# A change to a kernel

A Trainium2 kernel in raw Bass. Each change is traced through the code before it is run; then its result is given, and at the end why.

## The inputs

From the reference program:

~~~python
kernel_name = 'mk_gnn_resnorm_d4_gnn_r8_aa80c3'
~~~

The reference program's inputs, by name, type and shape:

~~~text
x: float32 [256, 768]
src: int32 [4352]
dst: int32 [4352]
edge_type_3: int32 [4352]
edge_type_34: int32 [4352]
L0_gnn_query_embs: float32 [8, 64, 768]
L0_gnn_W_rel1: float32 [3, 768, 768]
L0_gnn_W_root1: float32 [768, 768]
L0_gnn_b1: float32 [768]
L0_gnn_W_rel2: float32 [3, 768, 768]
L0_gnn_W_root2: float32 [768, 768]
L0_gnn_b2: float32 [768]
L0_gnn_Wg: float32 [768, 1536]
L0_gnn_bg: float32 [768]
L0_gnn_Wq: float32 [768, 1536]
L0_gnn_bq: float32 [768]
L1_gnn_W: float32 [768, 768]
L1_gnn_b: float32 [768]
L2_gnn_W1: float32 [3, 768, 768]
L2_gnn_q1: float32 [768, 4]
L2_gnn_k1: float32 [768, 4]
L2_gnn_b1: float32 [768]
L2_gnn_W2: float32 [3, 768, 768]
L2_gnn_q2: float32 [768, 1]
L2_gnn_k2: float32 [768, 1]
L2_gnn_b2: float32 [768]
L3_gnn_W_rel: float32 [34, 768, 768]
L3_gnn_W_root: float32 [768, 768]
L3_gnn_b_rgcn: float32 [768]
L3_gnn_W_gcn: float32 [768, 768]
L3_gnn_b_gcn: float32 [768]
~~~

## The kernel

This version passes the check below. Parts that the changes do not touch are left out, as marked.

~~~python
from contextlib import ExitStack
from itertools import product
import concourse.bass as bass
from concourse import mybir
P = 128
F32 = mybir.dt.float32
F32R = mybir.dt.float32r
BF16 = mybir.dt.bfloat16
I32 = mybir.dt.int32
ALU = mybir.AluOpType
ACT = mybir.ActivationFunctionType
AX = mybir.AxisListType
NODES, FEAT, EDGES = 256, 768, 4352
NT = NODES // P
KC = FEAT // P
EC = EDGES // P
HALF = FEAT // 2
# ... lines 18 to 33 left out
R3, R34 = 3, 34
HEADS1 = 4
SLOPE, MASKED = 0.2, 1e30
CAP = 2 * P
THIRD = FEAT // 3
# ... lines 39 to 42 left out
def build(nc, A):
    with ExitStack() as ctx:
        def sb(name, shape, dt=F32):
            return ctx.enter_context(nc.sbuf_tensor(name, shape, dt))
        def sem(name):
            return ctx.enter_context(nc.semaphore(name))
        PS = ctx.enter_context(nc.psum_tensor("PS", [P, 8, 512], F32))
        at_w = (nc.sbuf_base + 63) // 64 * 64
        W = [sb(f"W{i}", [P, KC, FEAT]) for i in range(2)]
        WR = [nc.alloc_sbuf_tensor_at(f"WR{i}", [P, KC, FEAT], F32R, offset=at_w + i * KC * FEAT * 4) for i in range(2)]
        xN, xT = sb("xN", [P, NT, FEAT]), sb("xT", [P, KC, NODES])
        xTR = nc.alloc_sbuf_tensor_at("xTR", [P, KC, NODES], F32R, offset=at_w + (2 * KC + NT) * FEAT * 4)
        at_h = (nc.sbuf_base + 63) // 64 * 64
# ... lines 56 to 62 stand in the diff
        ctx.enter_context(nc.sbuf_tensor("stretch", [P, 111 * 256], F32))
        def put(name, shape, dt, at):
            return nc.alloc_sbuf_tensor_at(name, shape, dt, offset=base + int(at * 1024))
        MT = [put(f"MT{i}", [P, KC, NODES], F32, 6 * i) for i in range(2)]
        CNT = put("CNT", [P, R3, NT, NODES], F32, 12)
        NRM = put("NRM", [P, R3, NT, NODES], F32, 18)
        arena = put("arena", [P, 14848], F32, 41)
        selmem = put("selmem", [P, 3072], F32, 99)
        ident, ones = sb("ident", [P, P]), sb("ones", [P, P])
        iota1, iotab = sb("iota1", [P, NODES]), sb("iotab", [P, NODES], BF16)
        relid = sb("relid", [P, R34])
        keys = sb("keys", [P, 4, EC], I32)
# ... lines 75 to 81 stand in the diff
        sd, rstd = sb("sd", [P, NT]), sb("rstd", [P, NT])
        eps = sb("eps", [P, 1])
        dinv = sb("dinv", [P, NT])
        nmax, first_exp = sb("nmax", [P, 8]), sb("first_exp", [P, 1])
        zsum, zinv = sb("zsum", [P, 8]), sb("zinv", [P, 8])
        def view(t, at, n, dt=F32):
            v = t[:, at:at + n]
            return v if dt == F32 else v.bitcast(dt)
        QH = [put(f"QH{h}", [P, UNITS, GATE_B, THIRD], F32R, 24 + 24 * h) for h in range(2)]
        SIGS, SIGP = (view(arena, 7936 + 1024 * i, 1024) for i in range(2))
        PRD = [view(arena, 9984 + 1024 * i, 1024) for i in range(2)] + [put(f"PRD{i}", [P, 1024], F32, 92 + 4 * i)[:] for i in (2, 3)]
        PRDP = [put(f"PRDP{i}", [P, 1024], F32, 4 * i)[:] for i in range(2)]
        QD = [view(arena, 12032 + 1024 * i, 1024) for i in range(2)]
        qiT, tanhT = put("qiT", [P, KC, NODES], F32, 100)[:], MT[0][:]
# ... lines 96 to 99 left out
            return PS[:, bank:bank + 3, :].rearrange("p b n -> p (b n)").rearrange("p (t q f) -> p t q f", t=NT, q=3)
        def query_rows(part, t, j, h):
            return QH[h][HQ * part:HQ * part + HQ, 3 * t:3 * t + 3].rearrange("p q (c j) f -> p j c q f", j=2)[:, j]
        def query_sums(t, j, h):
            return tiles3(3 * t)[QLEN * j + HQ * h:QLEN * j + HQ * h + HQ]
        def node_rows(part, b):
            return QH[0][64 + BN * part:64 + BN * part + BN, :, b, :].rearrange("p (t q) f -> p t q f", t=NT)
        E = [put(f"E{i}", [P, EC, NODES], BF16, 72 + 17 * i)[:] for i in range(2)]
        WL = [[put(f"WL{x}{b}", [P, KC, 2, P], F32R, 72 + 12 * b + 6 * i) for b in range(2)] for i, x in enumerate(("hi", "lo"))]
        def third_turned(Wm, q):
# ... lines 110 to 115 stand in the diff
        WT = [[put(f"WT{x}{b}", [P, KC, THIRD], F32R, 12 + 12 * b + 6 * i) for b in range(2)] for i, x in enumerate(("hi", "lo"))]
        PT = [view(arena, 12288 + 768 * i, 768).rearrange("p (c n) -> p c n", c=R3 * NT) for i in range(2)]
        SEL = put("SEL", [P, QUADS, P], F32R, 96)
        RED = view(selmem, 11 * 256, 256).rearrange("p (i m) -> p i m", i=QUADS)
        CN = view(selmem, 0, 1536).rearrange("p (t c) -> p t c", t=NT)
        NM = view(selmem, 1536, 1536).rearrange("p (t c) -> p t c", t=NT)
        OH = view(arena, 7936, 1156).rearrange("p (r c) -> p r c", r=R34)
        RUN = view(arena, 9092, 1156)
        KEEP = view(arena, 10248, 1156)
        OHB = view(arena, 11404, 578, BF16).rearrange("p (r c) -> p r c", r=R34)
        PRES, INCL, SLOT1 = (hN[0:R34, 0, 256 * i:256 * i + 256] for i in range(3))
        SLOTB = hN[0:R34, 1, 0:128].bitcast(BF16)
        WS = [[put(f"W{x}{q}", [P, KC, HALF], F32R, 41 + 18 * q + 9 * i) for q in range(3)] for i, x in enumerate(("hi", "lo"))]
        MS = [[put(f"M{x}{b}", [P, KC, NODES], F32R, (95 if b else 0) + 6 * i) for b in range(2)] for i, x in enumerate(("hi", "lo"))]
        XS = [nc.alloc_sbuf_tensor_at(f"X{x}", [P, NT, FEAT], F32R, offset=at_h + 6144 * i) for i, x in enumerate(("hi", "lo"))]
        BB = put("BB", [P, NT * NODES], F32R, 12)
        CT = [put(f"CT{j}", [P, NODES], F32R, 14 + j) for j in range(2)]
        YS = [[put(f"Y{x}{b}", [P, HALF], F32R, 16 + 3 * b + 1.5 * i) for b in range(2)] for i, x in enumerate(("hi", "lo"))]
# ... lines 134 to 141 left out
        KS = sb("KS", [P, 2 * R34, 2])
        t34f = sb("t34f", [P, 3, EC])
        offs = sb("offs", [P, R34])
        UT = sb("UT", [P, P])
        pidx1, onesb = sb("pidx1", [P, 1]), sb("onesb", [P, 1], BF16)
        bad, flag = sb("bad", [P, 2]), sb("flag", [P, 1], I32)
        rcs, rcm = sb("rcs", [P, 2, 2]), sb("rcm", [P, 2])
# ... lines 149 to 153 left out
        keys_in, x_in, bg_in, small_in, out_done = (sem(n) for n in ("keys_in", "x_in", "bg_in", "small_in", "out_done"))
# ... lines 155 to 179 left out
        h_turned, hN_ready = sem("h_turned"), sem("hN_ready")
        var_ready, sd_ready, ln_done, x_turned, xT_ready = (sem(n) for n in ("var_ready", "sd_ready", "ln_done", "x_turned", "xT_ready"))
        gcn_scaled, gcn_sum = sem("gcn_scaled"), sem("gcn_sum")
        cn_turned, cn_copied, cn_ready = sem("cn_turned"), sem("cn_copied"), sem("cn_ready")
        rows_done, xT_dve, hT_act, hT_dve, evicted = (sem(n) for n in ("rows_done", "xT_dve", "hT_act", "hT_dve", "evicted"))
        wl_hi, wl_ready, wl_used = sem("wl_hi"), sem("wl_ready"), sem("wl_used")
        hs_hi, hs_ready, mt_hi = sem("hs_hi"), sem("hs_ready"), sem("mt_hi")
        wt_hi, wt_ready, wt_used, ts_ready = sem("wt_hi"), sem("wt_ready"), sem("wt_used"), sem("ts_ready")
        xr_copied, xr_turned, xrT_copied = sem("xr_copied"), sem("xr_turned"), sem("xrT_copied")
        qk_done, qk_copied, qkn_done, qkn_copied = sem("qk_done"), sem("qk_copied"), sem("qkn_done"), sem("qkn_copied")
# ... lines 190 to 198 stand in the diff
                             "flag_ready"))
        tab_out, slots_in, rel_in, relt_ready = (sem(n) for n in ("tab_out", "slots_in", "rel_in", "relt_ready"))
        rows_looked, slot_found, place_ready, sort_done = (sem(n) for n in ("rows_looked", "slot_found", "place_ready", "sort_done"))
        xs_hi, xs_ready, oh_ready, b_done, bb_ready, c_done, rc_max, rc_ready = (
            sem(n) for n in ("xs_hi", "xs_ready", "oh_ready", "b_done", "bb_ready", "c_done", "rc_max", "rc_ready"))
        msum_done, ms_hi, ms_ready, w_hi, w_lo, y_done, y_hi, y_ready, scat_done, ct_ready = (
            sem(n) for n in ("msum_done", "ms_hi", "ms_ready", "w_hi", "w_lo", "y_done", "y_hi", "y_ready", "scat_done", "ct_ready"))
        turned = lambda a: a.rearrange("(t p) n -> p t n", t=KC)
        WgT, WqT = A["WgT"], A["WqT"]
        gate_w = [WgT[0:FEAT], WqT[0:FEAT], WqT[FEAT:]]
        stream = [WgT[FEAT:], A["W_root1"]] + [A["W_rel1"][r] for r in range(R3)] + gate_w
        stream += [A["W_root2"]] + [A["W_rel2"][r] for r in range(R3)] + gate_w
        stream += [A["L1_W"]] + [A["W1"][r] for r in range(R3)] + [A["W2"][r] for r in range(R3)] + [A["L3_root"]]
# ... lines 212 to 215 left out
        def _(sp):
            for i, n in enumerate(("src", "dst", "t3", "t34")):
                sp.dma_start(keys[:, i, :], A[n].rearrange("(p c) -> p c", c=EC)).then_inc(keys_in, 16)
            def queries(g, u, h):
                for j in range(4):
                    sp.dma_start(QD[h][HQ * j:HQ * j + HQ, :], A["qU"][u, HQ * h:HQ * h + HQ]).then_inc(qd_in[h], 16)
            for m, w in enumerate(stream):
# ... lines 223 to 237 left out
                if m < 2:
                    sp.dma_start(qT[m][:], turned(A["qT"])[:, :, m * NODES:(m + 1) * NODES]).then_inc(q_in[m], 16)
# ... lines 240 to 244 left out
                if m == 0:
                    for q in range(3):
                        cols = slice(q * THIRD, (q + 1) * THIRD)
                        sp.dma_start(W[0][:, :, cols], turned(w)[:, :, cols]).then_inc(w_in[0] if q == 2 else first_in[q], 16)
                else:
                    sp.dma_start(W[m % 2][:], turned(w)).then_inc(w_in[m % 2], 16)
            for n in range(2 * R34):
# ... lines 252 to 258 left out
                sp.dma_start(W[(FIRST34 + r) % 2][:, :, cols], turned(A["L3_rel"][r])[:, :, cols]).then_inc(rel_w_in[r % 2][q], 16)
            m = FIRST34 + R34
            sp.wait_ge(w_lo, 2 * R34 - 2)
            sp.dma_start(W[m % 2][:], turned(A["L3_gcn"])).then_inc(w_in[m % 2], 16)
            for t in range(NT):
                sp.wait_ge(ln_done, 2 * 3 + t + 1)
                sp.dma_start(A["out"][t * P:(t + 1) * P, :], xN[:, t, :]).then_inc(out_done, 16)
            sp.wait_ge(out_done, 16 * NT)
        @block.gpsimd
        def _(pool):
            steps = [0]
            def then(ins):
                steps[0] += 1
                ins.then_inc(pool_step, 1)
                pool.wait_ge(pool_step, steps[0])
# ... lines 274 to 276 left out
            pool.dma_start(biasN[:, 5, :], A["bg"].partition_broadcast(P)).then_inc(bg_in, 16)
# ... lines 278 to 294 left out
            pool.dma_start(xN[:], A["x"].rearrange("(t p) f -> p t f", p=P)).then_inc(x_in, 16)
            pool.dma_start(xT[:], turned(A["xT"])).then_inc(x_in, 16)
            def third_lo_first(w):
                part = third_turned(WR[(1 + w // 3) % 2], w % 3)
                pool.wait_ge(wr_hi, w + 1)
                nc.gpsimd.tensor_tensor(part, third_turned(W[(1 + w // 3) % 2], w % 3), WH[(w + 1) % 3][:].bitcast(F32),
                                        ALU.subtract).then_inc(wr_ready, 1)
            third_lo_first(0)
            third_lo_first(1)
            pool.wait_ge(cnt_summed, R3)
            pool.dma_start(RELT[:], A["t34"].partition_broadcast(R34)).then_inc(rel_in, 16)
# ... lines 306 to 313 stand in the diff
            pool.dma_start(slot_tabb.rearrange("(r n) -> r n", r=R34), SLOTB).then_inc(tab_out, 16)
            for w in range(9, 12):
                third_lo_first(w)
            pool.wait_ge(wr_used, 3 * (R3 + 1))
            for i, n in enumerate(("b_gcn", "L1_b", "L2_b1", "L2_b2", "b_rgcn")):
                pool.dma_start(biasN[:, i, :], A[n].partition_broadcast(P)).then_inc(small_in, 16)
            for g in range(2):
                pool.wait_ge(hg_ready, GATE_B * (g + 1))
                pool.dma_start(QH[1][64:P], QH[0][64:P]).then_inc(hg_copied, 16)
                for c in range(2, STEPS, 4):
                    u, h, k = c // UB, c // QUADS % 2, by_pool(c)
                    if c % QUADS == 2:
                        pool.wait_ge(qd_in[h], 64 * (g * UNITS + u + 1))
                    pool.wait_ge(attn_done, g * STEPS + c + 1)
# ... lines 328 to 333 stand in the diff
        @block.tensor
        def _(pe):
            def weights(m):
                pe.wait_ge(w_in[m % 2], 16 * (m // 2 + 1))
            def keep_busy(count, bank):
                for _ in range(count):
                    pe.matmul(PS[:, bank, 0:NODES], iotab[:, 0:P], iotab[:], start=True, stop=True)
            def natural(bank, T, Wm, first=True, last=True, ready=None, tile_sem=None):
                for t in range(NT):
                    if t and tile_sem:
                        mm.then_inc(tile_sem, 1)
                    for h in range(2):
                        for k in range(KC):
                            if ready and t == h == 0 and k % 2 == 0:
                                ready(k // 2)
                            mm = pe.matmul(PS[:, bank + 2 * t + h, 0:HALF], T[:, k, t * P:(t + 1) * P],
                                           Wm[:, k, h * HALF:(h + 1) * HALF],
                                           start=first and k == 0, stop=last and k == KC - 1, skip_group_check=not first)
                return mm
            def turned_product(bank, T, Wm, first=True, last=True, between=None, ready=None, bank_sem=None):
                for m in range(KC):
                    if between and m:
                        between(m - 1)
                    for k in range(KC):
                        if ready and m == 0 and k % 2 == 0:
                            ready(k // 2)
                        mm = pe.matmul(PS[:, bank + m // 2, (m % 2) * NODES:(m % 2 + 1) * NODES], Wm[:, k, m * P:(m + 1) * P],
                                       T[:, k, :], start=first and k == 0 and m % 2 == 0,
                                       stop=last and k == KC - 1 and m % 2 == 1, skip_group_check=True)
# ... lines 363 to 398 left out
            def natural3(T, Wm, bank=0, first=False, last=False, tiles=range(NT), thirds=range(3), ready=None):
                for t in tiles:
                    for q in thirds:
                        at = 3 * t + q
                        out = PS[:, bank + at // 2, (at % 2) * THIRD:(at % 2 + 1) * THIRD]
                        for k in range(KC):
                            if ready and at == 0 and k % 2 == 0:
                                ready(k // 2)
                            mm = pe.matmul(out, T[:, k, t * P:(t + 1) * P], Wm[:, k, q * THIRD:(q + 1) * THIRD],
                                           start=first and k == 0 and at % 2 == 0,
                                           stop=last and k == KC - 1 and at % 2 == 1, skip_group_check=True)
# ... lines 410 to 420 left out
            def turn_part(j):
                for t in range(NT):
                    for k in (2 * j, 2 * j + 1):
                        bank, at = (6 + t, k) if k < 4 else (5, 2 * t + k - 4)
                        mm = pe.transpose(PS[:, bank, at * P:(at + 1) * P], hT[:, k, t * P:(t + 1) * P], ident[:])
                return mm
            def to_turned(bank, N, ready=None):
                for t in range(NT):
                    if ready:
                        ready(t)
                    for k in range(KC):
# ... lines 432 to 436 left out
            for at in range(4 * 3):
                pe.matmul(PS[:, at // 2, (at % 2) * THIRD:(at % 2 + 1) * THIRD], ones[0:1, :],
                          biasN[0:1, 5, at % 3 * THIRD:(at % 3 + 1) * THIRD], start=at % 2 == 0, stop=False, skip_group_check=True)
# ... lines 440 to 462 left out
            def first_product(p):
                turn = 0
                T = (TS[0], xTR if p == 0 else TS[1])
                for q in range(3):
# ... lines 467 to 469 left out
                    for ks in ((0, 1, 2, 3), (4, 5)) if q == 0 else (range(KC),):
                        for c in range(2):
                            for k in ks:
# ... lines 473 to 477 left out
                                for a, b in ((0, 0), (1, 0), (0, 1)):
                                    mm = pe.matmul(PS[:, q, c * NODES:(c + 1) * NODES], Wq[b][:, k, c, :], T[a][:, k, :],
                                                   start=p == 0 and k == 0 and a == b == 0 and c == 0,
                                                   stop=p == R3 and k == KC - 1 and b == 1 and c == 1, skip_group_check=True)
# ... lines 482 to 487 left out
            def split_product(p, after_first=None):
                for q in range(3):
                    w = 3 * p + q
                    pe.wait_ge(wl_ready, w + 1)
                    for ks in ((0, 1, 2, 3), (4, 5)) if q == 0 else (range(KC),):
                        for c in range(2):
                            for k in ks:
# ... lines 495 to 499 left out
                                for a, b in ((0, 0), (1, 0), (0, 1)):
                                    mm = pe.matmul(PS[:, q, c * NODES:(c + 1) * NODES], WL[b][w % 2][:, k, c, :], TS[a][:, k, :],
                                                   start=p == 0 and k == 0 and a == b == 0 and c == 0,
                                                   stop=p == R3 and k == KC - 1 and b == 1 and c == 1, skip_group_check=True)
# ... lines 504 to 506 left out
            for g in range(2):
# ... lines 508 to 609 left out
                if g == 1:
                    keep_busy(18, 3)
# ... lines 612 to 620 left out
            for t in range(NT):
                for c in range(R3 * NT):
                    at = t * R3 * NT + c
                    mm = pe.transpose(PS[:, at // 4, (at % 4) * P:(at % 4 + 1) * P], CNT[:, c // NT, c % NT, t * P:(t + 1) * P], ident[:])
            mm.then_inc(cn_turned, 1)
            keep_busy(28, 3)
# ... lines 627 to 629 left out
            weights(m)
            natural(4, xT, W[m % 2], ready=x_ready(1), tile_sem=rows_done).then_inc(w_used, 1)
            def gcn_aggregate(n):
                for s in range(NT):
                    pe.wait_ge(gcn_scaled, 2 * n - 1 + s)
                    for t in range(NT):
                        for h in range(2):
                            mm = pe.matmul(PS[:, 2 * t + h, 0:HALF], AI[:, s, t * P:(t + 1) * P],
                                           hN[:, s, h * HALF:(h + 1) * HALF], start=s == 0, stop=s == NT - 1)
                        if s == NT - 1:
# ... lines 640 to 664 stand in the diff
                for q in range(3):
                    w = 3 * n + q
                    pe.wait_ge(wt_ready, w + 1)
                    if n % R3 == 2 and q == 0:
                        pe.wait_ge(xr_copied, n - 1)
                    for t in range(NT):
                        at = 3 * t + q
                        for i, (k, (a, b)) in enumerate(product(range(KC), ((0, 0), (1, 0), (0, 1)))):
                            if n % R3 == 0 and at == 0 and i % 6 == 0:
                                pe.wait_ge(ts_ready, n + k // 2 + 1)
# ... lines 675 to 697 stand in the diff
                    for c in range(R3 * NT):
                        r, s = divmod(c, NT)
                        mm = pe.matmul(PS[:, 4 - h % 2 * 2 + c // 4, (c % 4) * P:(c % 4 + 1) * P],
                                       qkN[:, s, r, H + h:H + h + 1].to_broadcast([P, P]), ident[:], start=True, stop=True)
                    mm.then_inc(key_spread, 1)
                def turn_probs(u):
                    pe.wait_ge(p_ready, u + 1)
                    if u > u0:
                        pe.wait_ge(pt_copied, u)
                    for c in range(R3 * NT):
                        mm = pe.transpose(PS[:, 6 + c // 4, (c % 4) * P:(c % 4 + 1) * P], EX[u % 2][:, c * P:(c + 1) * P], ident[:])
                    mm.then_inc(p_turned, 1)
                def weighted_sum(u):
# ... lines 711 to 714 left out
                    width = min(FEAT // H, HALF)
                    for part in range(FEAT // H // width):
                        at = h * (FEAT // H) + part * width
                        bank = u % 2 if l == 0 else 2 * t + part
                        for c in range(R3 * NT):
                            mm = pe.matmul(PS[:, bank, 0:width], PT[u % 2][:, c, :],
                                           XR[:, c // NT, c % NT, at:at + width], start=c == 0, stop=c == R3 * NT - 1)
                        mm.then_inc(att_sum, 1)
                for h in range(min(H, 2)):
                    spread_keys(h)
                keep_busy(30 if l == 0 else 52, 7)
                for i in range(2 * H):
                    turn_probs(u0 + i)
                    if i % 2 == 0 and i // 2 + 2 < H:
# ... lines 729 to 731 left out
                weighted_sum(u0 + 2 * H - 1)
                u0 += 2 * H
                if l == 0:
                    for t in range(NT):
                        if t:
                            keep_busy(18, 7)
                        pe.wait_ge(att_done, t + 1)
                        for k in range(KC):
# ... lines 740 to 742 left out
            keep_busy(18, 7)
# ... lines 744 to 777 left out
            def half_product(p, s):
# ... lines 779 to 784 left out
                for k in range(KC):
# ... lines 786 to 864 left out
        def _(act):
# ... lines 866 to 998 left out
            def third_hi(w):
# ... lines 1000 to 1003 left out
                if w >= 2:
                    act.wait_ge(wt_used, w - 1)
# ... lines 1006 to 1012 left out
                for i in range(3):
                    nc.scalar.copy(TS[0][:, 2 * i:2 * i + 2, :], PS[:, bank + i, :].rearrange("p (k n) -> p k n", k=2)
                                   ).then_inc(ts_hi, 1)
            turned_hi(0)
            u0 = 0
            for l, H in enumerate((HEADS1, 1)):
                def rows_out(r):
                    act.wait_ge(wt_used, 3 * (l * R3 + r + 1))
                    nc.scalar.copy(XR[:, r].rearrange("p t f -> p (t f)"),
                                   PS[:, 3 * (r % 2):3 * (r % 2) + 3, :].rearrange("p b n -> p (b n)")).then_inc(xr_copied, 1)
                for r in range(R3):
# ... lines 1024 to 1030 stand in the diff
                        if w == 0:
# ... lines 1032 to 1038 stand in the diff
                    if u >= 2:
                        act.wait_ge(exp_done, u - 1)
                    for r in range(R3):
                        ins = nc.scalar.activation(SC[u % 2][:, r * NODES:(r + 1) * NODES],
                                                   PS[:, 4 - h % 2 * 2 + r // 2, (r % 2) * NODES:(r % 2 + 1) * NODES], ACT.Identity,
                                                   bias=qkN[:, t, r, h:h + 1])
                    ins.then_inc(score_done, 1)
                def turned_probs(u):
                    act.wait_ge(p_turned, u + 1)
                    nc.scalar.copy(PT[u % 2], PS[:, 6:8, :].rearrange("p b (c n) -> p (b c) n", c=4)[:, 0:R3 * NT, :]
                                   ).then_inc(pt_copied, 1)
                scores(u0)
                for u in range(u0, u0 + 2 * H):
                    if u + 1 < u0 + 2 * H:
# ... lines 1053 to 1059 left out
                turned_probs(u0 + 2 * H - 1)
                u0 += 2 * H
# ... lines 1062 to 1139 left out
        def _(dve):
            steps = [0]
            def then(ins):
                steps[0] += 1
                ins.then_inc(dve_step, 1)
                dve.wait_ge(dve_step, steps[0])
# ... lines 1146 to 1153 left out
            then(V.tensor_scalar(keyf[:, 0:2, :], keyf[:, 0:2, :], 1.0, None, ALU.add))
            dve.wait_ge(consts, 1)
            then(V.scalar_tensor_tensor(out=ekey[:, 0, :], in0=keyf[:, 2, :], scalar=1.5, in1=keyf[:, 1, :], op0=ALU.is_lt, op1=ALU.mult))
            then(V.tensor_scalar(ekey[:, 1, :], keyf[:, 2, :], STEP - 1.0, 1.0, ALU.mult, ALU.add))
            for c in range(EC):
                V.tensor_scalar(S1[:, c, :], iotab[:], keyf[:, 0, c:c + 1], None, ALU.is_equal)
                V.tensor_scalar(E[1][:, c, :], iotab[:], ekey[:, 0, c:c + 1], ekey[:, 1, c:c + 1], ALU.is_equal, ALU.mult
                                ).then_inc(chunk_ready, 1)
            dve.wait_ge(chunk_ready, EC)
            for h in range(2):
# ... lines 1164 to 1166 left out
                then(V.tensor_scalar(NRM[:, 0], both, STEP / 4, 1.0 / STEP, ALU.subtract, ALU.mult))
                then(V.tensor_scalar(high, NRM[:, 0], ROUND, ROUND, ALU.add, ALU.subtract))
                then(V.scalar_tensor_tensor(out=low, in0=high, scalar=-STEP, in1=both, op0=ALU.mult, op1=ALU.add))
            V.tensor_tensor(CNT[:, 0], CNT[:, 0], NRM[:, 1], ALU.add).then_inc(cnt_copied, 1)
            V.tensor_tensor(CNT[:, 1], CNT[:, 1], NRM[:, 2], ALU.add).then_inc(cnt_copied, 1)
            then(V.scalar_tensor_tensor(out=ekey[:, 0, :], in0=keyf[:, 2, :], scalar=2.0, in1=keyf[:, 1, :], op0=ALU.is_equal, op1=ALU.mult))
            onehot(E[0], ekey[:, 0, :]).then_inc(e_ready, R3)
            onehot(E[1], keyf[:, 1, :]).then_inc(d1_ready, 1)
            def normalise_counts(n):
# ... lines 1176 to 1178 left out
                V.tensor_tensor(NRM[:, n], CNT[:, n], RC[:, 1, :].unsqueeze(1).to_broadcast([P, NT, NODES]), ALU.mult
# ... lines 1180 to 1202 left out
            V.tensor_tensor_scan(RUN, KEEP, OH.rearrange("p r c -> p (r c)"), 0.0, ALU.mult, ALU.add).then_inc(run_ready, 1)
            normalise_counts(2)
            then(V.tensor_tensor(AI[:], CNT[:, 0], CNT[:, 1], ALU.add))
            then(V.tensor_tensor(AI[:], AI[:], CNT[:, 2], ALU.add))
            dve.wait_ge(consts, 2)
            for s in range(NT):
                ins = V.tensor_tensor(AI[:, s, s * P:(s + 1) * P], AI[:, s, s * P:(s + 1) * P], ident[:], ALU.add)
# ... lines 1210 to 1216 left out
            then(V.tensor_tensor(RV, RV, offs[:].unsqueeze(2).to_broadcast([P, R34, EC]), ALU.add))
            then(V.tensor_tensor(RV, RV, OH, ALU.mult))
            then(V.tensor_reduce(t34f[:, 0, :], RV.rearrange("p r c -> p c r"), AX.X, ALU.add))
            sums_lo_first(1)
            then(V.tensor_scalar(t34f[:, 1, :], t34f[:, 0, :], float(P), 1.0, ALU.is_gt, ALU.add))
            then(V.tensor_scalar(t34f[:, 0, :], t34f[:, 0, :], float(P), None, ALU.add))
            then(V.scalar_tensor_tensor(out=t34f[:, 0, :], in0=t34f[:, 1, :], scalar=float(-P), in1=t34f[:, 0, :],
                                        op0=ALU.mult, op1=ALU.add))
            then(V.scalar_tensor_tensor(out=t34f[:, 1, :], in0=rel, scalar=2.0, in1=t34f[:, 1, :], op0=ALU.mult, op1=ALU.add))
            dve.wait_ge(c34_done, 1)
            C34 = PS[0:R34, 5, NODES:2 * NODES]
            V.tensor_reduce(bad[0:R34, 1:2], C34, AX.X, ALU.add)
            then(V.tensor_scalar(PRES, C34, 0.5, None, ALU.is_gt))
            then(V.tensor_tensor_scan(INCL, ones[0:R34, 0:1].to_broadcast([R34, NODES]), PRES, 0.0, ALU.mult, ALU.add))
            then(V.tensor_tensor(SLOT1, INCL, PRES, ALU.mult))
            V.tensor_copy(SLOTB, SLOT1).then_inc(slots_ready, 1)
            then(V.tensor_scalar(bad[0:R34, 0:1], INCL[:, NODES - 1:NODES], float(P), None, ALU.is_gt))
            V.scalar_tensor_tensor(out=bad[0:R34, 0:1], in0=bad[0:R34, 1:2], scalar=float(CAP), in1=bad[0:R34, 0:1],
                                   op0=ALU.is_gt, op1=ALU.add).then_inc(bad_ready, 1)
            dve.wait_ge(rel_in, 16)
            V.tensor_scalar(RELT[:], RELT[:], 1.0, pidx1[0:R34, 0:1], ALU.add, ALU.is_equal).then_inc(relt_ready, 1)
# ... lines 1238 to 1246 left out
            for c in range(EC):
                if c % 2 == 0:
                    dve.wait_ge(rows_looked, c // 2 + 1)
                V.tensor_tensor_reduce(E[1][:, c, :], PS[:, 3 + c // 2 % 3, (c % 2) * NODES:(c % 2 + 1) * NODES], E[1][:, c, :],
                                       1.0, 0.0, ALU.mult, ALU.add, t34f[:, 2, c:c + 1]).then_inc(slot_found, 1)
            dve.wait_ge(slot_found, EC)
            V.tensor_tensor(PVAL[:, :, :, 0], PCOL[:], keyf[:, 0, :].unsqueeze(2).to_broadcast([P, EC, COLS34]), ALU.mult)
            V.tensor_tensor(PVAL[:, :, :, 1], PCOL[:], t34f[:, 2, :].unsqueeze(2).to_broadcast([P, EC, COLS34]), ALU.mult
                            ).then_inc(place_ready, 1)
            sv = SEL[:].rearrange("p i (j l) -> p (i j) l", j=4)
            for i in range(4):
                rows = slice(32 * i, 32 * i + 32)
                V.tensor_copy(sv[rows], ident[rows, rows].unsqueeze(1 if i < 2 else 2).to_broadcast([32, BN, HQ])
# ... lines 1260 to 1267 left out
            for g in range(2):
# ... lines 1269 to 1280 left out
                for c in range(STEPS):
# ... lines 1282 to 1291 left out
                    V.tensor_tensor(PRD[k % 4], sig, QD[h], ALU.mult).then_inc(prod_done, 1)
# ... lines 1293 to 1305 left out
                for j in range(3):
# ... lines 1307 to 1311 left out
                    V.tensor_tensor(hqT[:, ks], PS[:, 3 + j, :].rearrange("p (k n) -> p k n", k=2), hqT[:, ks], ALU.add
                                    ).then_inc(aq_summed, 1)
                    dve.wait_ge(alpha_done, 3 * g + j + 1)
                    then(V.tensor_tensor(tanhT[:, ks], tanhT[:, ks], alphaT[:, ks], ALU.mult))
                    V.tensor_tensor(hT[:, ks, :], hT[:, ks, :], tanhT[:, ks], ALU.add).then_inc(gate_part, 1)
# ... lines 1317 to 1320 left out
                if g == 0:
# ... lines 1322 to 1325 left out
                    V.tensor_copy(hN[:, :, 512:FEAT], rest).then_inc(hN_ready, 1)
                else:
                    dve.wait_ge(part_turned, 3)
                    for t in range(NT):
                        then(V.tensor_tensor(xN[:, t, 0:512], PS[:, 6 + t, :], xN[:, t, 0:512], ALU.add))
                        V.bn_stats(stats[:, t, 0, :], xN[:, t, 0:HALF])
                    dve.wait_ge(part_turned, 4)
                    then(V.tensor_tensor(xN[:, :, 512:FEAT], rest, xN[:, :, 512:FEAT], ALU.add))
                    for t in range(NT):
                        ins = V.bn_stats(stats[:, t, 1, :], xN[:, t, HALF:FEAT])
# ... lines 1336 to 1352 left out
            def normalise(n):
# ... lines 1354 to 1358 left out
                for t in range(NT):
                    V.tensor_scalar(xN[:, t, :], xN[:, t, :], mv[:, t, 0:1], rstd[:, t:t + 1], ALU.subtract, ALU.mult).then_inc(ln_done, 1)
                dve.wait_ge(ln_done, 2 * n)
            def gcn_out(n, bias):
                then(V.tensor_tensor(xN[:], xN[:], biasN[:, bias, :].unsqueeze(1).to_broadcast([P, NT, FEAT]), ALU.add))
                for t in range(NT):
                    dve.wait_ge(gcn_sum, 2 * n - 1 + t)
                    xv = xN[:, t, :].rearrange("p (h f) -> p h f", h=2)
                    then(V.scalar_tensor_tensor(out=xv, in0=PS[:, 2 * t:2 * t + 2, 0:HALF], scalar=dinv[:, t:t + 1], in1=xv,
                                                op0=ALU.mult, op1=ALU.add))
# ... lines 1369 to 1371 left out
            dve.wait_ge(small_in, SMALL)
# ... lines 1373 to 1386 left out
                for i in range(3):
                    dve.wait_ge(ts_hi, 3 * l + i + 1)
                    V.tensor_tensor(TS[1][:, 2 * i:2 * i + 2, :], PS[:, 4 * l + i, :].rearrange("p (k n) -> p k n", k=2),
                                    TS[0][:, 2 * i:2 * i + 2, :].bitcast(F32), ALU.subtract).then_inc(ts_ready, 1)
            third_lo(0)
            rows_lo_turned(0)
            third_lo(1)
            dve.wait_ge(cn_copied, 1)
            V.tensor_scalar(NM, CN, 0.5, MASKED, ALU.is_lt, ALU.mult).then_inc(cn_ready, 1)
            dve.wait_ge(cn_ready, 1)
# ... lines 1397 to 1402 stand in the diff
                    if isinstance(x, int):
                        if 9 * l + x < 18:
# ... lines 1405 to 1422 stand in the diff
                    then(V.scalar_tensor_tensor(out=SC[u % 2], in0=SC[u % 2], scalar=SLOPE, in1=SC[u % 2],
                                                op0=ALU.mult, op1=ALU.min))
                    V.tensor_tensor_reduce(SC[u % 2], NM[:, (u - u0) % NT, :], SC[u % 2], 1.0, 3e38, ALU.add, ALU.min,
                                           nmax[:, c:c + 1]).then_inc(max_ready, 1)
                def head_out(u):
                    h, t = divmod(u, NT)
                    cols = slice(h * (FEAT // H), (h + 1) * (FEAT // H))
                    dve.wait_ge(att_sum, u + 1)
                    V.scalar_tensor_tensor(out=hN[:, t, cols], in0=PS[:, u % 2, 0:FEAT // H], scalar=zinv[:, u:u + 1],
                                           in1=biasN[:, bias, cols], op0=ALU.mult, op1=ALU.add).then_inc(evicted, 1)
                def elu(t):
                    flat = lambda a: a.rearrange("p a b -> p (a b)")
                    dve.wait_ge(evicted, 2 * H - 1 + t)
                    V.tensor_scalar(flat(MT[0][:, 3 * t:3 * t + 3, :]), hN[:, t, :], 0.0, None, ALU.min).then_inc(elu_min, 1)
                    then(V.tensor_scalar(hN[:, t, :], hN[:, t, :], 0.0, -1.0, ALU.max, ALU.add))
                    dve.wait_ge(elu_exp, t + 1)
                    V.tensor_tensor(hN[:, t, :], hN[:, t, :], flat(xT[:, 3 * t:3 * t + 3, :]), ALU.add).then_inc(att_done, 1)
                row_max(u0)
# ... lines 1441 to 1454 stand in the diff
                    head_out(2 * H - 1)
                    elu(1)
                else:
                    for t in range(NT):
                        for part in range(2):
                            dve.wait_ge(att_sum, u0 + 2 * t + part + 1)
                            xv = xN[:, t, part * HALF:(part + 1) * HALF]
                            then(V.scalar_tensor_tensor(out=xv, in0=PS[:, 2 * t + part, 0:HALF], scalar=zinv[:, t:t + 1], in1=xv,
                                                        op0=ALU.mult, op1=ALU.add))
                            ins = V.bn_stats(stats[:, t, part, :], xv)
                    then(ins)
                u0 += 2 * H
# ... lines 1467 to 1499 left out
            def rows_lo(w):
                p, s = divmod(w, 4)
                dve.wait_ge(y_hi, w + 1)
                V.scalar_tensor_tensor(out=YS[1][s % 2][:], in0=PS[:, 4 + s % 2, 0:HALF], scalar=rcs[:, p % 2, s // 2:s // 2 + 1],
                                       in1=YS[0][s % 2][:].bitcast(F32), op0=ALU.mult, op1=ALU.subtract).then_inc(y_ready, 1)
            def keys34(r, buf):
                return V.scalar_tensor_tensor(out=ekey[:, buf, :], in0=keyf[:, 3, :], scalar=relid[:, r], in1=keyf[:, 1, :],
                                              op0=ALU.is_equal, op1=ALU.mult)
# ... lines 1508 to 1512 left out
            def normalise34(r, j):
# ... lines 1514 to 1519 left out
                V.tensor_tensor(N34[j], A34[j], RC[:, 1, :].unsqueeze(1).to_broadcast([P, NT, NODES]), ALU.mult).then_inc(nrm_ready, 1)
# ... lines 1521 to 1563 left out
            for t in range(NT):
                V.tensor_tensor(hN[:, t, :].rearrange("p (h f) -> p h f", h=2), PS[:, 2 * t:2 * t + 2, 0:HALF],
                                biasN[:, 4, :].rearrange("p (h f) -> p h f", h=2), ALU.add).then_inc(h1_copied, 1)
# ... lines 1567 to 1570 left out
_IN = {
# ... lines 1572 to 1577 left out
    "W1": ("L2_gnn_W1", None), "qk1": (("L2_gnn_q1", "L2_gnn_k1"), "cols"), "L2_b1": ("L2_gnn_b1", None),
    "W2": ("L2_gnn_W2", None), "qk2": (("L2_gnn_q2", "L2_gnn_k2"), "cols"), "L2_b2": ("L2_gnn_b2", None),
# ... lines 1580 to 1582 left out
def kernel(**inputs):
# ... lines 1584 to 1588 left out
    for name, (source, layout) in _IN.items():
# ... lines 1590 to 1593 left out
        if layout in ("rows", "rowsT"):
# ... lines 1595 to 1602 left out
    handles["out"] = nc.dram_tensor("out", (NODES, FEAT), F32, kind="ExternalOutput").ap()
# ... lines 1604 to 1606 left out
~~~

## The check

Each version is built for the chip and then run in the instruction-level simulator with its race detector on. The run must end, and the outputs must be finite and agree with the reference within bounds. A version can fail by a data race, a semaphore race, a deadlock, NaN or inf, wrong values, a read of memory that it has not written, or a refusal by the build. The simulator fills memory that was never written with NaN and refuses most reads of bytes that still belong to an earlier tile.

## Change 1, to the kernel above

~~~diff
--- before.py
+++ after.py
@@ -56,7 +56,7 @@
         hN, hT = sb("hN", [P, NT, FEAT]), sb("hT", [P, KC, NODES])
         biasN = sb("biasN", [P, 6, FEAT])
         S1 = nc.alloc_sbuf_tensor_at("S1", [P, EC, NODES], BF16, offset=at_h)
-        SMALL = 16 * 7
+        SMALL = 16 * 6
         WH = [nc.alloc_sbuf_tensor_at(f"WH{i}", [P, KC, 2, P], F32R, offset=at_h + 1024 * (12 + 6 * i)) for i in range(3)]
         AI = sb("AI", [P, NT, NODES])
         base = (nc.sbuf_base + 63) // 64 * 64
@@ -75,7 +75,7 @@
         keyf = sb("keyf", [P, 4, EC])
         ekey = sb("ekey", [P, 2, EC])
         biasT = sb("biasT", [P, 3, KC])
-        qk1, qk2 = sb("qk1", [P, KC, 2 * HEADS1]), sb("qk2", [P, KC, 2])
+        qk1 = sb("qk1", [P, KC, 2 * HEADS1])
         qkN = sb("qkN", [P, NT, R3, 2 * HEADS1])
         RC = sb("RC", [P, 2, NODES])
         stats, mv = sb("stats", [P, NT, 2, 6]), sb("mv", [P, NT, 2])
@@ -110,6 +110,9 @@
             return Wm[:].rearrange("p k (c f) -> p k c f", c=KC)[:, :, 2 * q:2 * q + 2, :]
         XR = view(arena, 0, 4608).rearrange("p (r t f) -> p r t f", r=R3, t=NT)
         XT = view(arena, 4608, 4608).rearrange("p (r k n) -> p r k n", r=R3, k=KC)
+        QKB = view(arena, 4608, 2 * FEAT)
+        QKC = QKB.rearrange("p (f c) -> p c f", c=2)
+        SEEN = [view(arena, 6144 + FEAT * i, FEAT) for i in range(4)]
         SC = [view(arena, 9216 + 768 * i, 768) for i in range(2)]
         EX = [view(arena, 10752 + 768 * i, 768) for i in range(2)]
         TS = [put(f"T{x}", [P, KC, NODES], F32R, 6 * i) for i, x in enumerate(("hi", "lo"))]
@@ -190,9 +193,10 @@
         key_spread, score_done, max_ready, exp_done = sem("key_spread"), sem("score_done"), sem("max_ready"), sem("exp_done")
         p_ready, p_turned, pt_copied, att_sum, att_done = (sem(n) for n in ("p_ready", "p_turned", "pt_copied", "att_sum", "att_done"))
         elu_min, elu_exp = sem("elu_min"), sem("elu_exp")
+        qkb_in, row_half, qk_made = sem("qkb_in"), sem("row_half"), sem("qk_made")
         ts_hi, xrT_act = sem("ts_hi"), sem("xrT_act")
-        def dve_turned(l, j):
-            return 8 * l + (j + 1 if j < 7 else j)
+        def dve_turned(j):
+            return j + 1 if j < 7 else j
         enc_done, h1_copied, rel_done = sem("enc_done"), sem("h1_copied"), sem("rel_done")
         run_ready, offs_done, d1_ready, c34_done, slots_ready, bad_ready, bad_summed, flag_ready = (
             sem(n) for n in ("run_ready", "offs_done", "d1_ready", "c34_done", "slots_ready", "bad_ready", "bad_summed",
@@ -306,8 +310,7 @@
             third_lo_first(2)
             for i, n in enumerate(("b1", "b2", "bq")):
                 pool.dma_start(biasT[:, i, :], A[n].rearrange("(t p) -> p t", t=KC), allow_slow_non_contiguous=True).then_inc(relu_bias_in, 16)
-            for t, n in ((qk1, "qk1"), (qk2, "qk2")):
-                pool.dma_start(t[:], turned(A[n])).then_inc(small_in, 16)
+            pool.dma_start(qk1[:], turned(A["qk1"])).then_inc(small_in, 16)
             for w in range(3, 9):
                 third_lo_first(w)
             pool.wait_ge(slots_ready, 1)
@@ -328,6 +331,8 @@
                     if k >= 2:
                         pool.wait_ge(red_done, g * STEPS + c - 7)
                     nc.gpsimd.tensor_tensor(PRDP[k % 2], SIGP, QD[h], ALU.mult).then_inc(pool_prod, 1)
+            pool.wait_ge(qk_done, 1)
+            pool.dma_start(QKB, A["qk2"].rearrange("f c -> (f c)").partition_broadcast(P)).then_inc(qkb_in, 16)
             pool.wait_ge(tab_out, 16)
             pool.wait_ge(wt_used, 3 * 2 * R3)
             pool.dma_start(SLB[:], slot_tabb.partition_broadcast(P)).then_inc(slots_in, 16)
@@ -640,25 +645,25 @@
                             mm.then_inc(gcn_sum, 1)
             gcn_aggregate(1)
             keep_busy(26, 7)
-            def turn_rows(l, r):
-                pe.wait_ge(xr_copied, R3 * l + r + 1)
+            def turn_rows(r):
+                pe.wait_ge(xr_copied, r + 1)
                 for j in range(3 * r, 3 * r + 3):
                     if j >= 2:
-                        pe.wait_ge(xrT_copied, dve_turned(l, j - 2))
+                        pe.wait_ge(xrT_copied, dve_turned(j - 2))
                     for kk in range(2):
                         k = (2 * j + kk) % KC
                         for t in range(NT):
                             mm = pe.transpose(PS[:, 6 + j % 2, kk * NODES + t * P:kk * NODES + (t + 1) * P], XR[:, r, t, k * P:(k + 1) * P],
                                               ident[:])
                     mm.then_inc(xr_turned, 1)
-            def queries_keys(l, r, H, qk):
-                pe.wait_ge(xrT_copied, dve_turned(l, 3 * r + 2))
+            def queries_keys(r):
+                pe.wait_ge(xrT_copied, dve_turned(3 * r + 2))
                 if r == R3 - 1:
-                    pe.wait_ge(xrT_act, l + 1)
+                    pe.wait_ge(xrT_act, 1)
                 for t in range(NT):
-                    at = (t * R3 + r) * 2 * H
+                    at = (t * R3 + r) * 2 * HEADS1
                     for k in range(KC):
-                        mm = pe.matmul(PS[:, 3, at:at + 2 * H], XT[:, r, k, t * P:(t + 1) * P], qk[:, k, :],
+                        mm = pe.matmul(PS[:, 3, at:at + 2 * HEADS1], XT[:, r, k, t * P:(t + 1) * P], qk1[:, k, :],
                                        start=k == 0, stop=k == KC - 1)
                 return mm
             def rows(n, bank, after_second=None):
@@ -675,23 +680,32 @@
                             mm = pe.matmul(PS[:, bank + at // 2, (at % 2) * THIRD:(at % 2 + 1) * THIRD],
                                            TS[a][:, k, t * P:(t + 1) * P], WT[b][w % 2][:, k, :],
                                            start=i == 0 and at in (0, 3, 4), stop=i == 3 * KC - 1 and q == 2, skip_group_check=True)
+                        if n == 2 * R3 - 1 and at == 2:
+                            mm.then_inc(row_half, 1)
                     mm.then_inc(wt_used, 1)
                     if q == 1 and after_second:
                         after_second()
             to_turned(0, xN, ready=lambda t: pe.wait_ge(ln_done, 2 + t + 1)).then_inc(x_turned, 1)
             u0 = 0
-            for l, (H, qk) in enumerate(((HEADS1, qk1), (1, qk2))):
+            for l, H in enumerate((HEADS1, 1)):
                 keep_busy(11, 3 if l == 0 else 7)
                 rows(R3 * l, 0)
                 rows(R3 * l + 1, 3)
-                turn_rows(l, 0)
-                rows(R3 * l + 2, 0, after_second=lambda: turn_rows(l, 1))
-                pe.wait_ge(small_in, SMALL)
-                queries_keys(l, 0, H, qk)
-                queries_keys(l, 1, H, qk)
-                turn_rows(l, 2)
-                queries_keys(l, 2, H, qk).then_inc(qk_done, 1)
-                pe.wait_ge(qkn_copied, l + 1)
+                if l == 0:
+                    turn_rows(0)
+                    rows(2, 0, after_second=lambda: turn_rows(1))
+                    pe.wait_ge(small_in, SMALL)
+                    queries_keys(0)
+                    queries_keys(1)
+                    turn_rows(2)
+                    queries_keys(2).then_inc(qk_done, 1)
+                else:
+                    rows(R3 + 2, 0)
+                    keep_busy(18, 7)
+                if l == 0:
+                    pe.wait_ge(qkn_copied, 1)
+                else:
+                    pe.wait_ge(qk_made, 2 * R3 * NT)
                 def spread_keys(h):
                     if h >= 2:
                         pe.wait_ge(score_done, u0 + 2 * h - 2)
@@ -1024,7 +1038,8 @@
                     for w in range(9 * l + 3 * r, 9 * l + 3 * r + 3):
                         if w == 9 * l + 8:
                             rows_out(2)
-                            act.wait_ge(xr_turned, 9 * l + 8)
+                        if w == 8:
+                            act.wait_ge(xr_turned, 8)
                             nc.scalar.copy(XT[:, 2, 2:4, :], PS[:, 7, :].rearrange("p (k n) -> p k n", k=2)).then_inc(xrT_act, 1)
                         if w + 2 < 18:
                             third_hi(w + 2)
@@ -1032,7 +1047,10 @@
                             nc.scalar.activation(first_exp[:], eps[:], ACT.Exp)
                     if r < R3 - 1:
                         rows_out(r)
-                act.wait_ge(qkn_copied, l + 1)
+                if l == 0:
+                    act.wait_ge(qkn_copied, 1)
+                else:
+                    act.wait_ge(qk_made, 2 * R3 * NT)
                 def scores(u):
                     h, t = divmod(u - u0, NT)
                     act.wait_ge(key_spread, u0 // 2 + h + 1)
@@ -1397,6 +1415,8 @@
             u0 = 0
             for l, (H, bias) in enumerate(((HEADS1, 2), (1, 3))):
                 if l == 1:
+                    dve.wait_ge(qkb_in, 16)
+                    then(V.tensor_scalar(QKB, QKB, -1.0, None, ALU.mult))
                     rows_lo_turned(1)
                 order = [2, 3, 4, 5, 6, "r0", 7, 8, "r1", 9, "r2", 10]
                 for x in order:
@@ -1405,18 +1425,36 @@
                             third_lo(9 * l + x)
                         continue
                     r = int(x[1])
-                    for j in range(3 * r, 3 * r + 3):
+                    for j in range(3 * r, 3 * r + 3) if l == 0 else ():
                         if j == 7:
                             continue
                         k = 2 * j % KC
-                        dve.wait_ge(xr_turned, l * 9 + j + 1)
+                        dve.wait_ge(xr_turned, j + 1)
                         V.tensor_copy(XT[:, r, k:k + 2, :], PS[:, 6 + j % 2, :].rearrange("p (k n) -> p k n", k=2)
                                       ).then_inc(xrT_copied, 1)
+                    if l == 1:
+                        for t in range(NT):
+                            if r < R3 - 1:
+                                dve.wait_ge(xr_copied, R3 + r + 1)
+                                row = XR[:, r, t, :]
+                            else:
+                                if t == 0:
+                                    dve.wait_ge(row_half, 1)
+                                else:
+                                    dve.wait_ge(wt_used, 3 * 2 * R3)
+                                row = PS[:, 0:3, :].rearrange("p b n -> p (b n)")[:, t * FEAT:(t + 1) * FEAT]
+                            for c in range(2):
+                                n = 4 * r + 2 * t + c
+                                if n >= 4:
+                                    dve.wait_ge(qk_made, n - 3)
+                                V.tensor_tensor_reduce(SEEN[n % 4], row, QKC[:, c, :], 1.0, 0.0, ALU.mult, ALU.add,
+                                                       qkN[:, t, r, c:c + 1]).then_inc(qk_made, 1)
                     if r == 1 and l == 1:
                         then(V.tensor_tensor(xN[:], xN[:], biasN[:, bias, :].unsqueeze(1).to_broadcast([P, NT, FEAT]), ALU.add))
-                dve.wait_ge(qk_done, l + 1)
-                V.tensor_scalar(qkN[:, :, :, 0:2 * H], PS[:, 3, 0:NT * R3 * 2 * H].rearrange("p (t r h) -> p t r h", t=NT, r=R3),
-                                -1.0, None, ALU.mult).then_inc(qkn_copied, 1)
+                if l == 0:
+                    dve.wait_ge(qk_done, 1)
+                    V.tensor_scalar(qkN[:], PS[:, 3, 0:NT * R3 * 2 * H].rearrange("p (t r h) -> p t r h", t=NT, r=R3),
+                                    -1.0, None, ALU.mult).then_inc(qkn_copied, 1)
                 def row_max(u):
                     c = u % 8
                     dve.wait_ge(score_done, u + 1)
@@ -1441,14 +1479,14 @@
                 for u in range(u0, u0 + 2 * H):
                     if u + 1 < u0 + 2 * H:
                         row_max(u + 1)
-                    if l == 0 and u >= 2:
-                        head_out(u - 2)
                     dve.wait_ge(exp_done, u + 1)
                     c = u % 8
                     V.tensor_tensor_reduce(EX[u % 2], EX[u % 2], CN[:, (u - u0) % NT, :], 1.0, 1e-16, ALU.mult, ALU.add,
                                            zsum[:, c:c + 1]).then_inc(p_ready, 1)
                     dve.wait_ge(p_ready, u + 1)
                     then(V.reciprocal(zinv[:, c:c + 1], zsum[:, c:c + 1]))
+                    if l == 0 and u >= 2:
+                        head_out(u - 2)
                 if l == 0:
                     head_out(2 * H - 2)
                     elu(0)
~~~

### Trace

1. Hunks in order.
- `SMALL` goes from 112 to 96.
- The `qk2` tile is dropped.
- New arena views: `QKB`, floats 4608–6143; `QKC`, its de-interleaved view; `SEEN[0..3]`, floats 6144–9215.
- Semaphores `qkb_in`, `row_half` and `qk_made` are added, and `dve_turned` loses `l`.
- Of `qk1` and `qk2`, Pool loads only `qk1` under `small_in`, and later DMAs `qk2` into `QKB`.
- PE: `turn_rows` and `queries_keys` become layer 0 only. `rows(5)` raises `row_half`. Layer 1 runs `keep_busy(18, 7)` and waits `qk_made` 12.
- ACT: the `XT` copy runs at `w == 8` only, and layer 1 waits `qk_made` 12.
- DVE: layer 1 negates `QKB` and makes 12 dot products into `qkN`. Row 2 is read from PSUM banks 0–2.
- DVE: `head_out(u - 2)` moves after the reciprocal.

2. `SMALL`. The remaining increments are `qk1` plus five biases, 6 × 16 = 96. Both printed waits use the constant, and the total is the full sum, so no early completion of one DMA can stand for another. Closed.

3. Overlay. `XT` is arena floats 4608 to 9216. `QKB` takes 1536 of them and the four `SEEN` take 3072, which ends exactly at 9216, where `SC` starts. Could the `QKB` DMA overwrite `XT` while PE still reads it? Pool waits `qk_done` 1, which is on the last matmul of `queries_keys(2)`. The Trainium skill's TensorE page says MATMULs complete in program order, so all reads are over. The `XT` writers (DVE through `xrT_copied`, ACT through `xrT_act`) were awaited by PE before those reads. DVE itself waited `qk_done` 1 before layer 1, which covers `SEEN`. Closed.

4. DMA operand. `A["qk2"]` has layout "cols" and was loaded by `turned` into [P, 6, 2], so it is 768 × 2. Flattened it is 1536, f-major, and it is broadcast to 128 partitions. `QKC[:, c, :]` has stride 2 and picks column c. DVE waits `qkb_in` 16, negates through `then`, and only afterwards reads it. The sign matches the old `-1.0` copy. Closed.

5. Does Pool stall on `qk_done`? PE's `queries_keys` needs `small_in` 96, and those DMAs precede the wait in Pool order. Nothing Pool issues after the wait (`SLB`, at `wt_used` 18) is named by a printed layer 0 wait. DVE layer 1 waits `qkb_in`, which Pool can give once layer 0's queries finish. No cycle.

6. DVE order in layer 1: `third_lo` 11–15, r0, 16, 17, r1, r2.
- r0 waits `xr_copied` 4. ACT's `rows_out(0)` needs `wt_used` 12, that is `rows(3)` with `w` 9–11, whose lows are already issued.
- ACT issues `third_hi(16)` after that copy, so `third_lo(16)` behind r0 makes no cycle.
- `third_hi(17)` needs `wt_used` 16, that is `rows(5)` q=0. PE there needs `xr_copied` 4 and `wt_ready` 16, and both are available.
- r1 waits `xr_copied` 5, which is given before `third_hi(17)`.
- Of the other engines, r2 waits only on PE.

No deadlock.

7. `rows(5, 0)` visits `at` as 0,3 then 1,4 then 2,5. `row_half` is on the last matmul of at=2, when thirds 0, 1 and 2 of tile 0 are complete. DVE's t=0 row is floats 0–767, banks 0 and 1. Does PE still write those banks? Only at=5 remains, in bank 2 (5 // 2). So there is no PE/DVE bank clash. For t=1, DVE waits `wt_used` 18, raised by at=5, and reads banks 1 and 2. `row_half` and `wt_used` sit on different matmuls.

8. ACT's `rows_out(2)` also waits `wt_used` 18 and reads banks 0–2. Does anything keep it apart from DVE's reads? Nothing printed does: both may read banks 1 and 2 together. The skill's PSUM page counts read against read on one bank and quadrant as a collision on the chip, returning wrong data. This stays open as a chip hazard. For the check, no byte is written by either side, so no ordering of values is at stake; whether its detector models read-read bank clashes is not shown.

9. The twelve reductions: n = 4r + 2t + c runs 0 to 11.
- n=0–3 do not wait. n=4 waits `qk_made` 1, the previous user of `SEEN[0]`. n=11 waits 8, the user of `SEEN[3]`.
- The final total 2·3·2 = 12 equals both waits.
- Operands: a row in SBUF, or one PSUM input, with an SBUF second input; legal for DVE. All start at partition 0.
- Accumulators land in `qkN[:, t, r, 0:2]`. With H=1, ACT reads index h=0 (q) and PE reads H+h=1 (k). Layout agrees.
- Layer 0 readers of `qkN` finished: DVE waited every `score_done`, and ACT's scores waited `key_spread`.

10. Removed waits. PE formerly learned of `xr_copied` 5 and 6 through `turn_rows`.
- `spread_keys(0)` writes banks 4 and 5, left by `rows(4)`. `qk_made` 12 follows DVE's wait for `xr_copied` 5. Ordered.
- `weighted_sum` writes banks 0–3 and reads `XR[:, 2]`. `turn_probs` first waits `p_ready`, which DVE raises after `exp_done` from ACT. ACT's FIFO puts that after `rows_out(2)`. Ordered, and DVE's PSUM reads are covered by `qk_made` 12.
- `keep_busy(18, 7)` uses bank 7, already used by the earlier `keep_busy(11, 7)`. `rows` uses banks 0–5, so no reader remains there.

11. Later use of floats 4608–9215: `WS` for q=1 lies at 59–77 KB, the same bytes. ACT waited `qk_made` 12 before layer 1 scores, so its later writes follow all DVE use. Other reuse sits in lines left out.

12. Moved `head_out`. At u, DVE waits `exp_done` u+1 before evicting u−2. PE's `weighted_sum(u-2)` reuses the bank of u−4, evicted at iteration u−2, so `turn_probs(u-1)` and `turn_probs(u)` are not held behind the moved line. Iterations 2–7 evict units 0–5, and the tail evicts 6 and 7; `zinv` of each is written earlier. The body of `weighted_sum`'s wait is left out. Closed on the printed lines.

13. ACT: `rows_out(2)` still runs at `w` 8 and 17, and the `xr_turned` 8 wait and copy only at 8. Layer 0's `qkN[:]` covers 2·4 = 8 columns, the full tile.

14. Weighing: counts, overlays and orders all close. The riskiest new access is DVE's direct PSUM read in r2. Against PE it is closed by `if n == 2 * R3 - 1 and at == 2:`, since only bank 2 is written afterwards. Against ACT's read of the same banks nothing orders it, but both only read. The forecast is a pass, with a bank conflict as the main alternative.

Verdict before the run: it passes the check (chance of passing: 70 in 100).

### Result

The version failed with a data race.

~~~text
PsumBankConflict: PSUM bank conflict (core 0): DVE READ(PS) and the earlier Activation READ(PS) both use PSUM bank 0, partitions 0-31, and nothing orders them: the earlier instruction is Activation instruction #373 and engine DVE is only synchronized with Activation instructions through #372.
Prior Instruction I-9169 : ACT TensorCopy wait:S[wt_used]>=18 out=[dt.float32@arena_60_set+3072:[[14848, 128], [1, 1536]]] in=[dt.float32@PS_set:[[4096, 128], [1, 1536]]]  update:S[xr_copied]++1
Current Instruction I-11078 : DVE TENSOR_TENSOR_REDUCE wait:S[qk_made]>=5 out=[dt.float32@arena_60_set+6144:[[14848, 128], [1, 768]], dt.float32@qkN_set+16:[[48, 128], [1, 1]]] in=[dt.float32@PS_set:[[4096, 128], [1, 768]], dt.float32@arena_60_set+4608:[[14848, 128], [2, 768]], 0, 1] isa_opcode=174 verify=True op_name=TENSOR_TENSOR_REDUCE rd1_en=True subdim=0 shape=CustomDveShape.TTSS imm2=0.0 row=1 perf_max=0 stateful=False 
~~~

## Trying a fix

Step 8 found this: DVE's `qk_made` >= 5 names n=8, row 2's first reduction, against layer 1's `rows_out(2)`, ACT #373, both reading bank 0. One wait must order them; ACT already needs `qk_made` 12 next, so its copy should follow that count.

~~~diff
--- before.py
+++ after.py
@@ -1038,4 +1038,6 @@
                     for w in range(9 * l + 3 * r, 9 * l + 3 * r + 3):
                         if w == 9 * l + 8:
+                            if l == 1:
+                                act.wait_ge(qk_made, 2 * R3 * NT)
                             rows_out(2)
                         if w == 8:
~~~

ACT's layer 1 copy now follows all twelve reductions, so banks 0 to 2 have one reader at a time. No cycle appears: DVE's row 2 needs only `row_half`, `wt_used` 18 and its own `qk_made`, and the last `third_hi` precedes the copy. PE's later writes to those banks still follow `p_ready`, hence ACT's copy. A pass is likely; the main risk is a later fault that this one hid. Chance of passing: 88 in 100.

The patched version passed the check.

The run confirms that the added wait removes the reported conflict and that no later fault stood behind it in the simulator; the patched version was not run on a chip. It cures the fault by a real ordering and adds none beyond need, since the twelfth reduction is the last to read these banks. It gives up the overlap of ACT's copy with row 2's reductions. The later layer 1 `qk_made` wait is now already met.

## Why change 1 failed

Deciding rule: two engines' reads of one PSUM bank and partitions need an order between them, by the run's own message and by the Trainium skill's PSUM page. Waits on PE's `wt_used` and `row_half` give none. Before the change DVE read the turned copies in banks 6 and 7 here, so ACT's copy had banks 0–2 to itself.

A chip would meet this fault where the reads overlap: the page measured a ScalarE read with a VectorE read raising `PSUM_COLLISION`, and the colliding readers mostly get wrong data.

The trace in hindsight. Step 8 reached the pair and cited the right page, then let it go: "no byte is written by either side, so no ordering of values is at stake". It noted that the detector's view of read-read clashes was not shown, yet leaned on two reads needing no order in the check. Step 14 repeated this with "both only read", and its "orders all close" was false, since step 8 had found no order for this pair.

Step 8 also named only "banks 1 and 2". Tile 0's reads cover banks 0 and 1, so bank 0 is shared as well. Step 7 had those numbers but tested them against PE alone.

The printed code was enough to see that no other wait helps: in layer 1 DVE's `xr_copied` waits, for r = 0 and 1, stop at 5, before this copy, and ACT first waited `qk_made` after `rows_out(2)`.

To carry over. When a change gives a PSUM bank a second reader on another engine, look for a wait that orders the two readers by bank and quadrant; a shared wait on the producer does not order them, and that neither reader writes does not make an order needless.
